# A change to a kernel

A Trainium2 kernel in raw Bass. Each change is traced through the code before it is run; then its result is given, and at the end why.

## The inputs

From the reference program:

~~~python
kernel_name = 'mk_seq_preln_d1_jaxref_r4_a655c6'
~~~

The reference program's inputs, by name, type and shape:

~~~text
L0_attn_x: float32 [4, 512, 512]
L0_attn_Wq: float32 [512, 512]
L0_attn_bq: float32 [512]
L0_attn_Wk: float32 [512, 512]
L0_attn_bk: float32 [512]
L0_attn_Wv: float32 [512, 512]
L0_attn_bv: float32 [512]
L0_attn_Wbeta: float32 [512, 4]
L0_attn_bbeta: float32 [4]
L0_attn_Walpha: float32 [512, 4]
L0_attn_balpha: float32 [4]
L0_ffn_gate_W_packed: int32 [4096, 256]
L0_ffn_gate_scales: float32 [4096, 16]
L0_ffn_up_W_packed: int32 [4096, 256]
L0_ffn_up_scales: float32 [4096, 16]
L0_ffn_down_W_packed: int32 [512, 2048]
L0_ffn_down_scales: float32 [512, 128]
~~~

## The kernel

This version passes the check below. Parts that the changes do not touch are left out, as marked.

~~~python
from contextlib import ExitStack
import concourse.bass as bass
from concourse import mybir
F32 = mybir.dt.float32
F16 = mybir.dt.float16
I32 = mybir.dt.int32
ALU = mybir.AluOpType
ACT = mybir.ActivationFunctionType
NT = 16
NG = 8
NI = NG * 16
XS = 2.0 ** 9
QS = 2.0 ** 10
WS = 2.0 ** 8
IS = 2.0 ** -2
LS = 2.0 ** 8
CODE = WS * 2.0 ** 14
GK = 0.7978845608028654
CUB = 0.044715
class Waits:
    def __init__(self, eng):
        self.eng, self.seen = eng, {}
    def wait_ge(self, sem, value):
        if self.seen.get(sem.name, 0) < value:
            self.eng.wait_ge(sem, value)
            self.seen[sem.name] = value
class Banks:
    def __init__(self, ring):
        self.ring, self.turn, self.freed = ring, 0, {bank: [] for bank in range(8)}
    def take(self, pe, *free):
        bank = self.ring[self.turn % len(self.ring)]
        self.turn += 1
        for sem, value in self.freed[bank]:
            pe.wait_ge(sem, value)
        self.freed[bank] = free
        return bank
KQ = [(kind, h) for h in range(4) for kind in "kq"]
QKV_EARLY = ([(kind, 0, h) for kind in "kq" for h in range(4)] + [("v", 0, h) for h in range(3)]
             + [("k", 1, 0)])
QKV_FIRST = [("k", 1, 2), ("q", 1, 2), ("k", 1, 3), ("q", 1, 3)]
XP = [(0, 0), (1, 0), (0, 1)]
WORDER = {1: 0, 0: 4, 2: 8}
LA, BETA, CD, TD, W2B = 0, 5, 6, 7, 8
GS = 1.0 / (XS * WS)
G0 = 0
def fills(T):
    b, c = T // 4, T % 4
    out = [QKV_FIRST[c]] if b == 0 else []
    if b in (1, 2):
        out += [(kind, b + 1, h) for kind, h in KQ[2 * c:2 * c + 2]]
    if T + 3 < NT:
        out.append(("v", (T + 3) // 4, (T + 3) % 4))
    return out
def nth(i):
    return i + 1 if i < 32 else (i ^ 1) + 1
def on_pool(i):
    return 8 <= i < 15 and i != 11 or 32 <= i < NI - 2
ILO = {}
for _i in sorted(range(NI), key=nth):
    ILO[_i] = 1 + sum(on_pool(j) == on_pool(_i) for j in ILO)
PRODUCT = {name: n + 1 for n, name in enumerate(("P1", "P5", "P7", "P6", "P4", "P3", "P2"))}
COMBINED = {name: n + 1 for n, name in enumerate(("U2", "U3", "odd", "ends", "even"))}
def pair_base(kind, m, each):
    return each * (2 * (m - 16) + (kind == "up"))
def whi_count(k, nib):
    if k < 12:
        return 2 * k + nib + 1
    g, c = k // 6 - 2, k % 6
    return 24 + 10 * g + (1, 2 + nib, 4, 5 + nib, 7 + nib, 9 + nib)[c]
def wlo_count(k, nib):
    if k < 12:
        return 2 * k + nib + 1
    g, c = k // 6 - 2, k % 6
    return 24 + 6 * g + {0: 1, 2: 2, 4: 3 + nib, 5: 5 + nib}[c]
def pair_count(k):
    return 2 * (k // 6 - 2) + k % 6 // 2 + 1
def block_kernel(nc, x, wqkv, bqk, bv, wab, bab, codes, scales, out, cla):
    with ExitStack() as ctx:
        def sb(name, shape, dt):
            return ctx.enter_context(nc.sbuf_tensor(name, shape, dt))
        def sem(name):
            return ctx.enter_context(nc.semaphore(name))
        X1 = sb("X1", [128, NT, 512], F32)
        XT = sb("XT", [128, 2, 4, NT * 128], F16)
        WR0 = sb("WR0", [128, 2, 12, 512], F16)
        WR1 = sb("WR1", [128, 2, 12, 512], F16)
        REG = sb("REG", [128, 2, 2, 2048], F32)
# ... lines 88 to 94 left out
        bqk_s = sb("bqk_s", [128, 8], F32)
# ... lines 96 to 106 left out
        def two(ap):
            return ap.rearrange("p (s n) -> p s n", s=2)
# ... lines 109 to 119 left out
        WRX = bigA[:, :].bitcast(F16).rearrange("p (g a s k n) -> p g a s k n", g=2, a=2, s=3, k=2)
        R = [two(bigB[:, 512 * j:512 * j + 512]) for j in range(4)]
        GX = [two(bigD[:, 0:512].bitcast(F16)), two(bigD[:, 512:1024].bitcast(F16))]
        GX = [[two(half_set[:, a, :]) for a in range(2)] for half_set in GX]
# ... lines 124 to 126 left out
        def wide(kind, g, a, j):
            if kind == "up":
                return WRX[:, g % 2, a, j]
            return XT[:, a, 0:2, 512 * j + 256:512 * j + 512] if g % 2 else GX[j][a]
        s5b, tS = bigB[:, 0:256], bigB[:, 512:1024]
        wf2 = two(bigC[:, :])
        TB = [REG[:, b % 2, b // 2, :].bitcast(F16).rearrange("p (a t k n) -> p a t k n", a=2, t=4, k=2)
              for b in range(4)]
        WR = [WR0, WR1]
        wq = WR1[:, :, :, :].rearrange("p a m n -> p (a m n)").rearrange("p (a k n) -> p a k n", a=2, k=4)
        qT = REG[:, 0, :, :].rearrange("p b (h t) -> p b h t", h=4)
        kT = REG[:, 1, :, :].rearrange("p b (h t) -> p b h t", h=4)
        flat = vv[:, :, :].rearrange("p a n -> p (a n)")
        stage = WR0[:, :, :, :].rearrange("p a m n -> p (a m n)").bitcast(F32)
        wsrc = [stage[:, 2048 * j:2048 * j + 2048].rearrange("p (k n) -> p k n", k=4) for j in range(3)]
        ihl_r = flat[:, 0:2048].bitcast(F16).rearrange("p (s a t) -> p s a t", s=4, a=2)
        PS = [ctx.enter_context(nc.psum_tensor(f"ps{i}", [128, 512], F32)) for i in range(8)]
        def h4(ap):
            return ap.rearrange("p (h t) -> p h t", h=4)
        def tiles(ap, odd):
            return ap.rearrange("p k (u e n) -> p k u e n", u=2, e=2)[:, :, :, odd, :]
        def flat4(ap):
            return ap.rearrange("p (k u n) -> p k u n", k=2, u=2)
        def small4(i, T):
            return sm[:, i, 4 * T:4 * T + 4]
        def slot(i):
            n, j = i // 4, i % 4
            return ihl_r[:, j] if n >= 3 and n % 2 else ihl_s[:, j]
        def pair(i):
            return (PS[2], PS[3]) if i < 12 or i % 2 else (PS[4], PS[5])
        def half_bank(kind, name):
            first = 2 if kind == "gate" else 0
            j, o = {"P1": (first, 0), "P5": (first + 1, 0), "P7": (4, 0), "P6": (5, 0), "P4": (first + 1, 0),
                    "P3": (first, 256), "P2": (first, 0)}[name]
            return PS[j][:, o:o + 256]
        def place(k):
            return k % 2 if k < 12 else 0
        def loaded(k):
            return 32 * (k // 2 + 1 if k < 12 else k - 5)
        u16 = tb[:, :].bitcast(F16)
        s_x = [sem(f"s_in{b}") for b in range(7)]
        s_w = [sem(f"s_w{j}") for j in range(3)]
        s_const, s_out = sem("s_const"), sem("s_out")
        s_chunk = [sem(f"s_chunk{k}") for k in range(2)]
        s_setup = sem("s_setup")
        s_stat = {tag: sem(f"s_stat_{tag}") for tag in ("n1", "n2")}
        s_rstd = {tag: sem(f"s_rstd_{tag}") for tag in ("n1", "n2")}
        s_xh = {tag: sem(f"s_xh_{tag}") for tag in ("n1", "n2")}
        s_turn = {tag: sem(f"s_turn_{tag}") for tag in ("n1", "n2")}
        s_hi = {tag: sem(f"s_hi_{tag}") for tag in ("n1", "n2")}
        s_lo = {tag: sem(f"s_lo_{tag}") for tag in ("n1", "n2")}
        s_logit, s_wabh, s_wab, s_wqh, s_wql = (sem(n) for n in ("s_logit", "s_wabh", "s_wab", "s_wqh", "s_wql"))
        s_mm = {kind: sem(f"s_mm_{kind}") for kind in "qkv"}
        s_qkv = {kind: sem(f"s_{kind}") for kind in "qkv"}
# ... lines 181 to 191 left out
        s_dq, s_whi, s_wlo, s_wl1 = (sem(n) for n in ("s_dq", "s_whi", "s_wlo", "s_wl1"))
        s_chain, s_shi, s_wsum = (sem(n) for n in ("s_chain", "s_shi", "s_wsum"))
        s_R, s_T, s_thi, s_tlo = (sem(n) for n in ("s_R", "s_T", "s_thi", "s_tlo"))
        s_prod, s_snap, s_comb = sem("s_prod"), sem("s_snap"), sem("s_comb")
        def ilo(i):
            return (s_ilop if on_pool(i) else s_ilov), ILO[i]
        def x1(T):
            return (s_x1, 3 * (T // 4) + T % 4) if T % 4 else (s_yla, T + 1)
        bank_of = {}
        banks = Banks([0, 1, 5, 6, 7])
        block = ctx.enter_context(nc.Block())
        @block.tensor
        def _(eng):
            pe = Waits(eng)
            def turn(tag, T):
                s = T % 2
                pe.wait_ge(s_xh[tag], T + 1)
                if tag == "n1" and T == 0:
                    pe.wait_ge(s_setup, 4)
                bank = bank_of[tag, T] = banks.take(pe, (s_lo[tag], T + 1))
                for kt in range(4):
                    if tag == "n2":
                        src = xh[:, s, 256 * (kt // 2) + kt % 2:256 * (kt // 2) + 256:2]
                    else:
                        src = xh[:, s, 128 * kt:128 * kt + 128]
                    t = eng.transpose(PS[bank][:, 128 * kt:128 * kt + 128], src, ident[:, :])
                t.then_inc(s_turn[tag], 1)
            def logits(T):
                pe.wait_ge(s_hi["n1"], T + 1)
                pe.wait_ge(s_lo["n1"], T + 1)
                pe.wait_ge(s_wab, 1)
                n = 0
                for kt in range(4):
                    for xp, wp in XP:
                        mm = eng.matmul(PS[4][:, 8 * T:8 * T + 8], XT[:, xp, kt, 128 * T:128 * T + 128],
                                        wab_h[:, wp, kt, :], start=(n == 0), stop=(n == 11))
                        n += 1
                mm.then_inc(s_logit, 1)
            def qkv(kind, b, h):
                pe.wait_ge(s_hi["n1"], 4 * b + 4)
                pe.wait_ge(s_lo["n1"], 4 * b + 4)
                j, done = "qkv".index(kind), 4 * b + h + 1
                bank = bank_of[kind, b, h] = banks.take(pe, (s_qkv[kind], done))
                n = 0
                for kt in range(4):
                    pe.wait_ge(s_wqh, WORDER[j] + kt + 1)
                    pe.wait_ge(s_wql, WORDER[j] + kt + 1)
                    for xp, wp in XP:
                        xs = XT[:, xp, kt, 512 * b:512 * b + 512]
                        if kind == "v":
                            lhs, rhs = xs[:, 128 * h:128 * h + 128], wq[:, wp, kt, 1024:1536]
                        else:
                            o = 512 * j + 128 * h
                            lhs, rhs = wq[:, wp, kt, o:o + 128], xs
                        mm = eng.matmul(PS[bank][:, :], lhs, rhs, start=(n == 0), stop=(n == 11))
                        n += 1
                mm.then_inc(s_mm[kind], 1)
            def gates_sum():
                pe.wait_ge(s_gatea, 3)
                pe.wait_ge(s_gatev, 1)
                pe.wait_ge(s_setup, 6)
                for i, m in enumerate((upper, ones, lower)):
                    mm = eng.matmul(PS[4][:, 64 * i:64 * i + 64], m[:, :], sm[:, 0, :], start=True, stop=True)
                mm = eng.matmul(PS[4][0:64, 192:320], sm[:, 0, :], upper[:, :], start=True, stop=True)
                mm.then_inc(s_cum, 1)
            def decay(T):
                s = T % 2
                bank = bank_of["dec", T] = banks.take(pe, (s_dec, T + 1))
                pe.wait_ge(s_setup, 7)
                pe.wait_ge(s_lau, T + 1)
                eng.matmul(PS[bank][:, :], lower_h[:, :], lau[:, s, 0, :], start=True, stop=False)
                eng.matmul(PS[bank][:, :], lower_h[:, :], lau[:, s, 1, :], start=False, stop=True).then_inc(s_D, 1)
            def head(T):
                b, c = T // 4, T % 4
                pe.wait_ge(s_qkv["q"], 4 * b + 4)
                pe.wait_ge(s_qkv["k"], 4 * b + 4)
                free = [(s_ss, T + 1)] + ([(s_kw, 3 * b + c + 1)] if c < 3 else [])
                kn = bank_of["kn", T] = banks.take(pe, *free)
                for h in range(4):
                    t = eng.transpose(PS[kn][:, 128 * h:128 * h + 128],
                                      kT[:, b % 2, h, 128 * c:128 * c + 128], ident[:, :])
                t.then_inc(s_kn, 1)
                if T >= 1:
                    pe.wait_ge(s_attn, T)
                else:
                    pe.wait_ge(s_gatea, 6)
                    pe.wait_ge(s_cla, 2)
                for h in range(4):
                    mm = eng.matmul(PS[4][:, 128 * h:128 * h + 128], kT[:, b % 2, h, 128 * c:128 * c + 128],
                                    qT[:, b % 2, h, 128 * c:128 * c + 128], start=True, stop=True)
                mm.then_inc(s_S, 1)
            def mid(T):
                b, c = T // 4, T % 4
                pe.wait_ge(s_qkv["v"], T + 1)
                if c < 3:
                    dl = bank_of["dl", T] = banks.take(pe, (s_state, 3 * b + c + 1))
# ... lines 288 to 305 left out
            def weights(k, nib):
                pe.wait_ge(s_whi, whi_count(k, nib))
                if k >= 12 and k % 6 in (1, 3):
                    pe.wait_ge(s_wsum, pair_count(k))
                else:
                    pe.wait_ge(s_wlo, wlo_count(k, nib))
# ... lines 312 to 353 left out
                def comb(j):
                    return lambda wp, kt: wide(kind, g, wp, j)[:, kt, 128 * u:128 * u + 128]
                def left(k, o):
                    return lambda wp, kt: buf[:, wp, base + k + kt, o:o + 128]
                def toks(k, o):
                    return lambda xp, kt: XT[:, xp, k + kt, t0 + o:t0 + o + 256]
                def sums(t):
                    return lambda xp, kt: TB[b][:, xp, t, kt, :]
                def product(name, w, x):
                    n = 0
                    for kt in range(2):
                        for xp, wp in XP:
                            mm = eng.matmul(half_bank(kind, name), w(wp, kt), x(xp, kt), start=(n == 0), stop=(n == 5))
                            n += 1
                    mm.then_inc(s_prod, 1)
# ... lines 369 to 388 left out
                    pe.wait_ge(*ilo(4 * n + j))
                    for ip, wp in ((0, 0), (0, 1), (1, 0)):
                        mm = eng.matmul(PS[bank][:, :], ih[:, ip, 128 * tt:128 * tt + 128], buf[:, wp, 8 + j, :],
                                        start=(m == 0), stop=(m == 11))
                        m += 1
                mm.then_inc(s_dn, 1)
            for T in range(4):
                turn("n1", T)
            for T in range(4, NT):
                qkv(*QKV_EARLY[T - 4])
                turn("n1", T)
                logits(T - 4)
            qkv("q", 1, 0)
            for T in range(NT - 4, NT):
                logits(T)
            qkv("k", 1, 1)
            gates_sum()
            qkv("q", 1, 1)
            decay(0)
            for T in range(NT):
                i, fill = T - 4, fills(T)
                head(T)
# ... lines 411 to 445 left out
        def _(eng):
            ac = Waits(eng)
            def turn(tag, T):
                ac.wait_ge(s_turn[tag], T + 1)
                eng.copy(XT[:, 0, :, 128 * T:128 * T + 128], h4(PS[bank_of[tag, T]][:, :])).then_inc(s_hi[tag], 1)
            def weights_high(j, ks):
                ac.wait_ge(s_w[j], 16)
                for k in ks:
                    eng.mul(wq[:, 0, k, 512 * j:512 * j + 512], wsrc[j][:, k, :], QS).then_inc(s_wqh, 1)
            def project(kind, b, h):
                if kind == "q":
                    ac.wait_ge(s_const, 64)
                    ac.wait_ge(s_mm["q"], 4 * b + h + 1)
                    eng.activation(qT[:, b % 2, h, :], PS[bank_of["q", b, h]][:, :], ACT.Identity,
                                   bias=bqk_s[:, h:h + 1], scale=1.0 / (XS * QS)).then_inc(s_qkv["q"], 1)
            def gates():
                ac.wait_ge(s_gatev, 3)
                eng.activation(sm[:, 0, :], sm[:, 0, :], ACT.Exp).then_inc(s_gatea, 1)
                eng.activation(sm[:, 1, :], sm[:, 1, :], ACT.Exp).then_inc(s_gatea, 1)
                ac.wait_ge(s_gatev, 8)
                eng.activation(sm[:, 0, :], sm[:, 0, :], ACT.Ln).then_inc(s_gatea, 1)
                eng.activation(sm[:, 2, :], sm[:, 2, :], ACT.Ln).then_inc(s_gatea, 1)
                ac.wait_ge(s_gatea, 3)
                eng.mul(la_h[:, 0, :], sm[:, 0, :], LS).then_inc(s_gatea, 1)
                ac.wait_ge(s_cum, 1)
                eng.activation(sm[:, 6:9, :], PS[4][:, 0:192].rearrange("p (a n) -> p a n", a=3),
                               ACT.Exp).then_inc(s_gatea, 1)
            def decay(T):
                if T < 2:
                    ac.wait_ge(s_D, T + 1)
                    eng.activation(dec[:, T % 2, :], PS[bank_of["dec", T]][:, :], ACT.Exp,
                                   scale=1.0 / LS).then_inc(s_dec, 1)
                else:
                    ac.wait_ge(s_lau, T + 1)
                    ac.wait_ge(s_attn, T - 1)
                    eng.activation(dec[:, T % 2, :], rows[:, T % 2, :], ACT.Exp).then_inc(s_dec, 1)
            def norms_of_k(T):
                s, kn = T % 2, PS[bank_of["kn", T]]
                ac.wait_ge(s_kn, T + 1)
                if T >= 1:
                    ac.wait_ge(s_ss, T)
                if T >= 2:
                    ac.wait_ge(s_kscale, 4 * (T - 2) + 2)
                for h in range(4):
                    sq = eng.activation(junk[:, 128 * h:128 * h + 128], kn[:, 128 * h:128 * h + 128], ACT.Square,
                                        accum_out=kn_s[:, s, 0, h:h + 1])
                sq.then_inc(s_ss, 1)
            def square(i, pg):
                if i >= 2:
                    ac.wait_ge(*ilo(i - 2))
                eng.activation(fw[:, i % 2, :], pg, ACT.Square, scale=CUB ** 0.5 * GS).then_inc(s_sq, 1)
            def tanh(i):
                w = fw[:, i % 2, :]
                ac.wait_ge(s_pp, nth(i))
                eng.activation(w, w, ACT.Tanh, scale=GK * GS).then_inc(s_tanh, 1)
            def gelu(i, pg):
                if i >= 2:
                    ac.wait_ge(*ilo(i - 2))
                eng.activation(fw[:, i % 2, :], pg, ACT.Gelu_apprx_tanh, scale=GS).then_inc(s_gelu, 1)
            def inter_high(i):
                n = i // 4
                ac.wait_ge(s_inter, nth(i))
                before = n - 1 if n < 3 else (2 if n == 4 else (n - 2 if n > 4 else -1))
                if before >= 0:
                    ac.wait_ge(s_dn, 4 * before + 4)
                if n == 3:
                    ac.wait_ge(s_yl, NT)
                eng.copy(slot(i)[:, 0, :], fw[:, i % 2, :]).then_inc(s_ihi, 1)
            def act_tile(i):
                pg = pair(i)[0][:, :]
                ac.wait_ge(s_gu["gate"], i + 1)
                if i < G0:
                    square(i, pg)
                    tanh(i)
                else:
                    gelu(i, pg)
                inter_high(i)
            def dq_mul(k):
                g, buf = k // 6, WR[k // 6 % 2]
                for nib in range(2):
                    ac.wait_ge(s_dq, 6 * k + 5 + nib)
                    if g == 0:
                        ac.wait_ge(s_wql, 12)
                    if g == 1:
                        ac.wait_ge(s_mm["v"], 16)
                    if g >= 2:
                        ac.wait_ge(s_dn, 16 * (g - 1))
                    eng.copy(buf[:, 0, 2 * (k % 6) + nib, :], wf[:, nib, :]).then_inc(s_whi, 1)
            def dq_first(k):
                base, buf = k % 6 * 2, WR[k // 6 % 2]
                ac.wait_ge(s_dq, 6 * k + 6)
                ac.wait_ge(s_dn, 16 * (k // 6 - 1))
                eng.copy(tiles(buf[:, 0, base:base + 2, :], 0), tiles(wf[:, :, :], 0)).then_inc(s_whi, 1)
            def dq_second(k):
                base, buf = k % 6 * 2, WR[k // 6 % 2]
                for nib in range(2):
                    ac.wait_ge(s_dq, 6 * k + 5 + nib)
                    eng.copy(buf[:, 0, base + nib, :], wf2[:, nib, :]).then_inc(s_whi, 1)
            def dequant(k):
                if k >= 12 and k % 6 < 4:
                    (dq_second if k % 2 else dq_first)(k)
                else:
                    dq_mul(k)
            def dq_sums(k):
                g, base = k // 6, k % 6 // 2 * 4
                kind = "up" if base else "gate"
                a11, a21, a12 = tiles(wf[:, :, :], 0), tiles(wf[:, :, :], 1), tiles(wf2, 0)
                def high(j):
                    return wide(kind, g, 0, j).rearrange("p k (u n) -> p k u n", u=2)
                ac.wait_ge(s_chain, 4 * pair_count(k))
                for src, hi in ((a21, tiles(WR[g % 2][:, 0, base:base + 2, :], 1)), (a11, high(0)),
                                (flat4(tS), high(1)), (a12, high(2))):
                    eng.copy(hi, src).then_inc(s_shi, 1)
            def token_sums(b):
                ac.wait_ge(s_T, 4 * b + 4)
                ac.wait_ge(s_yg, 12)
                for t, q in enumerate((0, 3, 1, 2)):
                    eng.copy(TB[b][:, 0, t], R[q]).then_inc(s_thi, 1)
# ... lines 564 to 574 left out
                if kind == "up":
                    ac.wait_ge(s_comb, pair_base("gate", m, 5) + COMBINED["ends"])
                elif m > 16:
                    ac.wait_ge(s_comb, pair_base("up", m - 1, 5) + COMBINED["ends"])
                ac.wait_ge(s_prod, pair_base(kind, m, 7) + PRODUCT["P5"])
                eng.copy(s5b, half_bank(kind, "P5")).then_inc(s_snap, 1)
            for T in range(4):
                if T == 3:
                    weights_high(1, range(3))
                if T >= 1:
                    turn("n1", T - 1)
            turn("n1", 3)
            weights_high(1, [3])
            ac.wait_ge(s_const, 64)
            eng.mul(wab_h[:, 0, :, :], wab_f[:, :, :], QS).then_inc(s_wabh, 1)
            for T in range(4, NT):
                if T > 4:
                    project(*QKV_EARLY[T - 5])
                if T in (5, 9):
                    weights_high(0 if T == 5 else 2, range(4))
                turn("n1", T)
            gates()
            project("q", 1, 0)
            decay(0)
            project("q", 1, 1)
            dk = 0
# ... lines 601 to 648 left out
        def _(eng):
            dv = Waits(eng)
            def stats(tag, T):
                s = T % 2
                if tag == "n1":
                    dv.wait_ge(s_x[(0, 4, 5, 6)[T] if T < 4 else T // 4], 16)
                else:
                    dv.wait_ge(*x1(T))
                eng.bn_stats(bst[:, s, :], X1[:, T, :]).then_inc(s_stat[tag], 1)
                dv.wait_ge(s_stat[tag], 2 * T + 1)
                eng.bn_aggr(mv[:, s, :], bst[:, s, :]).then_inc(s_stat[tag], 1)
            def apply(tag, T):
                s = T % 2
                dv.wait_ge(s_rstd[tag], 2 * T + 2)
                if T >= 2:
                    dv.wait_ge(s_turn[tag], T - 1)
                elif tag == "n2":
                    dv.wait_ge(s_turn["n1"], NT - 1 + T)
                eng.tensor_scalar(xh[:, s, :], X1[:, T, :], mv[:, s, 0:1], rs[:, s, 1:2], ALU.subtract,
                                  ALU.mult).then_inc(s_xh[tag], 1)
            def turn_low(tag, T):
                hi, lo = (XT[:, a, :, 128 * T:128 * T + 128] for a in range(2))
                dv.wait_ge(s_hi[tag], T + 1)
                eng.tensor_tensor(lo, h4(PS[bank_of[tag, T]][:, :]), hi, ALU.subtract).then_inc(s_lo[tag], 1)
            def weights_low(j, ks):
                dv.wait_ge(s_w[j], 16)
                for k in ks:
                    hi, lo = (wq[:, a, k, 512 * j:512 * j + 512] for a in range(2))
                    dv.wait_ge(s_wqh, WORDER[j] + k + 1)
                    eng.scalar_tensor_tensor(lo, wsrc[j][:, k, :], QS, hi, ALU.mult, ALU.subtract).then_inc(s_wql, 1)
            def project(kind, b, h):
                f, done = 1.0 / (XS * QS), 4 * b + h + 1
                if kind == "v":
                    dv.wait_ge(s_const, 64)
                    dv.wait_ge(s_mm["v"], done)
                    if b >= 1:
                        dv.wait_ge(s_yl, done - 4)
                    eng.scalar_tensor_tensor(vv[:, h, :], PS[bank_of["v", b, h]][:, :], f, bvb[:, :], ALU.mult,
                                             ALU.add).then_inc(s_qkv["v"], 1)
                elif kind == "k":
                    dv.wait_ge(s_const, 64)
                    dv.wait_ge(s_mm["k"], done)
                    eng.tensor_scalar(kT[:, b % 2, h, :], PS[bank_of["k", b, h]][:, :], f, bqk_s[:, 4 + h:5 + h],
                                      ALU.mult, ALU.add).then_inc(s_qkv["k"], 1)
            def S(i):
                return sm[:, i, :].rearrange("p (t h) -> p t h", h=4)
            def gates():
                za, zb = z[:, :, 0:4], z[:, :, 4:8]
                dv.wait_ge(s_logit, NT)
                eng.scalar_tensor_tensor(
                    z[:, :, :], PS[4][:, 0:128].rearrange("p (t g) -> p t g", g=8), 1.0 / (XS * QS),
                    babb[:, :].unsqueeze(1).broadcast_to([128, NT, 8]), ALU.mult, ALU.add).then_inc(s_gatev, 1)
                dv.wait_ge(s_gatev, 1)
                eng.tensor_scalar(S(0), za, -1.0, 80.0, ALU.mult, ALU.min).then_inc(s_gatev, 1)
                eng.scalar_tensor_tensor(S(1), zb, -1.0, zb, ALU.mult, ALU.min).then_inc(s_gatev, 1)
                dv.wait_ge(s_gatea, 2)
                eng.tensor_scalar(sm[:, 0, :], sm[:, 0, :], 1.0, None, ALU.add).then_inc(s_gatev, 1)
                eng.tensor_scalar(sm[:, 2, :], sm[:, 1, :], 1.0, None, ALU.add).then_inc(s_gatev, 1)
                dv.wait_ge(s_gatev, 5)
                eng.reciprocal(sm[:, 0, :], sm[:, 0, :]).then_inc(s_gatev, 1)
                eng.tensor_scalar(sm[:, 3, :], sm[:, 2, :], -1.0, None, ALU.add).then_inc(s_gatev, 1)
                dv.wait_ge(s_gatev, 7)
                eng.tensor_scalar(sm[:, 0, :], sm[:, 0, :], 1e-6, None, ALU.add).then_inc(s_gatev, 1)
                eng.tensor_scalar(sm[:, 4, :], sm[:, 3, :], 0.0, None, ALU.is_equal).then_inc(s_gatev, 1)
                eng.tensor_scalar(sm[:, 3, :], sm[:, 3, :], 1e-9, None, ALU.max).then_inc(s_gatev, 1)
                dv.wait_ge(s_gatev, 10)
                eng.reciprocal(sm[:, 3, :], sm[:, 3, :]).then_inc(s_gatev, 1)
                dv.wait_ge(s_gatea, 4)
                dv.wait_ge(s_gatev, 11)
                eng.tensor_tensor(sm[:, 2, :], sm[:, 2, :], sm[:, 3, :], ALU.mult).then_inc(s_gatev, 1)
                dv.wait_ge(s_gatev, 12)
                eng.tensor_tensor(sm[:, 2, :], sm[:, 2, :], sm[:, 4, :], ALU.add).then_inc(s_gatev, 1)
                dv.wait_ge(s_gatev, 13)
                eng.tensor_tensor(sm[:, 2, :], sm[:, 2, :], sm[:, 1, :], ALU.mult).then_inc(s_gatev, 1)
                dv.wait_ge(s_gatev, 14)
                eng.scalar_tensor_tensor(S(5), zb, 0.0, S(2), ALU.max, ALU.add).then_inc(s_gatev, 1)
                dv.wait_ge(s_gatea, 6)
                eng.tensor_copy(cla_t, PS[4][0:64, 192:320]).then_inc(s_cla, 1)
                eng.tensor_copy(sm[:, 1, :], PS[4][:, 0:64]).then_inc(s_cla, 1)
                dv.wait_ge(s_gatev, 15)
                eng.tensor_tensor(sm[:, 8, :], sm[:, 8, :], sm[:, 5, :], ALU.mult).then_inc(s_gatev, 1)
# ... lines 730 to 777 left out
            def gelu_in(i, pg):
                w = fw[:, i % 2, :]
                dv.wait_ge(s_sq, nth(i))
                eng.scalar_tensor_tensor(w, w, 1.0, pg, ALU.add, ALU.mult).then_inc(s_pp, 1)
            def gelu_out(i, pg):
                w = fw[:, i % 2, :]
                dv.wait_ge(s_tanh, nth(i))
                eng.scalar_tensor_tensor(w, w, 1.0, pg, ALU.add, ALU.mult).then_inc(s_wg, 1)
                dv.wait_ge(s_wg, nth(i))
            def inter(i, pu):
                w, f = fw[:, i % 2, :], (0.5 * GS * GS if i < G0 else GS) * IS
                if i >= G0:
                    dv.wait_ge(s_gelu, nth(i) - G0)
                eng.scalar_tensor_tensor(w, w, f, pu, ALU.mult, ALU.mult).then_inc(s_inter, 1)
            def inter_low(i):
                if not on_pool(i):
                    ih = slot(i)
                    dv.wait_ge(s_ihi, nth(i))
                    eng.tensor_tensor(ih[:, 1, :], fw[:, i % 2, :], ih[:, 0, :], ALU.subtract).then_inc(s_ilov, 1)
            def act_tile(i):
                pg, pu = pair(i)
                if i < G0:
                    gelu_in(i, pg[:, :])
                    gelu_out(i, pg[:, :])
                dv.wait_ge(s_gu["up"], i + 1)
                inter(i, pu[:, :])
                inter_low(i)
            def gather(n, tt):
                T = 4 * (n % 4) + tt
                dv.wait_ge(s_dn, 4 * n + tt + 1)
                eng.scalar_tensor_tensor(X1[:, T, :], PS[bank_of["dn", n, tt]][:, :], 1.0 / (WS * IS), X1[:, T, :],
                                         ALU.mult, ALU.add).then_inc(s_ev, 1)
            def dq_bits(k):
                s = place(k)
                dv.wait_ge(s_chunk[s], loaded(k))
                eng.scalar_tensor_tensor(raw[s], raw[s], 12, raw[s], ALU.logical_shift_left,
                                         ALU.bitwise_or).then_inc(s_dq, 1)
                dv.wait_ge(s_dq, 6 * k + 1)
                eng.tensor_scalar(tb[:, :], raw[s], 9, 0x0E000E00, ALU.logical_shift_left,
                                  ALU.bitwise_and).then_inc(s_dq, 1)
                eng.tensor_scalar(raw[s], raw[s], 12, -0x7FFF8000, ALU.logical_shift_left,
                                  ALU.bitwise_and).then_inc(s_dq, 1)
                dv.wait_ge(s_dq, 6 * k + 3)
                eng.tensor_tensor(tb[:, :], tb[:, :], raw[s], ALU.bitwise_or).then_inc(s_dq, 1)
# ... lines 822 to 842 left out
            def token_sums(b):
                dv.wait_ge(s_R, 4 * b + 4)
                for n, (out, x, y) in enumerate(((0, 1, 0), (1, 3, 1), (3, 3, 0), (2, 2, 3))):
                    if n:
                        dv.wait_ge(s_T, 4 * b + n)
                    eng.tensor_tensor(R[out], R[x], R[y], ALU.subtract).then_inc(s_T, 1)
            def combine(kind, m):
                v, at = vals[kind], pair_base(kind, m, 5)
# ... lines 851 to 863 left out
                eng.tensor_tensor(v[:, :, 256:512], v[:, :, 256:512], s5b.unsqueeze(1).broadcast_to([128, 2, 256]),
                                  ALU.add).then_inc(s_comb, 1)
                dv.wait_ge(s_comb, at + 4)
                dv.wait_ge(s_prod, prod + PRODUCT["P2"])
                eng.tensor_tensor(v[:, 0, :], v[:, 0, :], PS[2 if kind == "gate" else 0][:, :],
                                  ALU.add).then_inc(s_comb, 1)
            for T in range(4):
                stats("n1", T)
                if T >= 1:
                    apply("n1", T - 1)
                if T >= 2:
                    turn_low("n1", T - 2)
            apply("n1", 3)
            weights_low(1, [0])
            turn_low("n1", 2)
            turn_low("n1", 3)
            weights_low(1, [1, 2, 3])
            dv.wait_ge(s_const, 64)
            dv.wait_ge(s_wabh, 1)
            eng.scalar_tensor_tensor(wab_h[:, 1, :, :], wab_f[:, :, :], QS, wab_h[:, 0, :, :], ALU.mult,
                                     ALU.subtract).then_inc(s_wab, 1)
            stats("n1", 4)
            for T in range(4, NT):
                if T + 1 < NT:
                    stats("n1", T + 1)
                apply("n1", T)
                if T > 4:
                    project(*QKV_EARLY[T - 5])
                if 5 <= T < 8:
                    weights_low(0, [[0, 1], [2], [3]][T - 5])
                if 9 <= T < 11:
                    weights_low(2, [2 * T - 18, 2 * T - 17])
                turn_low("n1", T)
            project(*QKV_EARLY[11])
            gates()
            project("k", 1, 1)
            dq_bits(0)
            dk = 0
            for T in range(NT):
                i, fill = T - 4, fills(T)
                if T >= 1:
                    apply("n2", T - 1)
# ... lines 906 to 982 left out
        def _(eng):
            pl = Waits(eng)
            def norm_scale(tag, T):
                s = T % 2
                pl.wait_ge(s_stat[tag], 2 * T + 2)
                eng.tensor_scalar(rs[:, s, 0:1], mv[:, s, 1:2], 1e-5, XS ** -2, ALU.add,
                                  ALU.mult).then_inc(s_rstd[tag], 1)
                pl.wait_ge(s_rstd[tag], 2 * T + 1)
                eng.tensor_tensor(rs[:, s, 1:2], rs[:, s, 0:1], half[:, 0:1], ALU.pow).then_inc(s_rstd[tag], 1)
            def gates():
                pl.wait_ge(s_gatea, 5)
                eng.tensor_scalar(lau_t[:, :], sm[:, 0, :], LS, None, ALU.mult).then_inc(s_gatep, 1)
                pl.wait_ge(s_gatep, 1)
                eng.tensor_tensor(la_h[:, 1, :], lau_t[:, :], la_h[:, 0, :], ALU.subtract).then_inc(s_gatep, 1)
            def decay_rows(T):
                pl.wait_ge(s_gatep, 2)
                pl.wait_ge(s_setup, 5)
                if T < 2:
                    for p in range(2):
                        last = eng.tensor_tensor(
                            h4(lau[:, T, p, :]), upper[:, :].unsqueeze(1).broadcast_to([128, 4, 128]),
                            la_h[:, p, 4 * T:4 * T + 4].unsqueeze(2).broadcast_to([128, 4, 128]), ALU.mult)
                    last.then_inc(s_lau, 1)
                else:
                    row = h4(rows[:, T % 2, :])
                    pl.wait_ge(s_rows[T % 2], 16 * (T // 2))
                    pl.wait_ge(s_cla, 2)
                    eng.tensor_tensor(row, row, small4(1, T).unsqueeze(2).broadcast_to([128, 4, 128]),
                                      ALU.subtract).then_inc(s_lau, 1)
            def decay_mask(T):
                s = T % 2
                pl.wait_ge(s_dec, T + 1)
                eng.affine_select(out=h4(dec[:, s, :]), in_=h4(dec[:, s, :]), compare_op=ALU.is_ge, fill=0.0,
                                  base=0, pattern=[[0, 4], [1, 128]], channel_multiplier=-1).then_inc(s_mask, 1)
            def head(T):
                b, c, s = T // 4, T % 4, T % 2
                pl.wait_ge(s_ss, T + 1)
                pl.wait_ge(s_gatev, 16)
                if T >= 2 and (T - 2) % 4 < 3:
                    pl.wait_ge(s_kw, 3 * ((T - 2) // 4) + (T - 2) % 4 + 1)
                eng.tensor_scalar(kn_s[:, s, 1, :], kn_s[:, s, 0, :], 1e-24, None, ALU.max).then_inc(s_kscale, 1)
                pl.wait_ge(s_kscale, 4 * T + 1)
                eng.tensor_tensor(kn_s[:, s, 2, :], kn_s[:, s, 1, :], half[:, :], ALU.pow).then_inc(s_kscale, 1)
                pl.wait_ge(s_kscale, 4 * T + 2)
                eng.tensor_tensor(kn_s[:, s, 4, :], kn_s[:, s, 2, :], small4(W2B, T), ALU.mult).then_inc(s_kscale, 1)
                eng.tensor_tensor(kn_s[:, s, 3, :], kn_s[:, s, 2, :], small4(BETA, T), ALU.mult).then_inc(s_kscale, 1)
                if T >= 1:
                    norm_scale("n2", T - 1)
                pl.wait_ge(s_mask, T + 1)
                pl.wait_ge(s_kscale, 4 * T + 4)
                eng.tensor_tensor(h4(dec[:, s, :]), h4(dec[:, s, :]),
                                  kn_s[:, s, 3, :].unsqueeze(2).broadcast_to([128, 4, 128]),
                                  ALU.mult).then_inc(s_decw, 1)
            def inter_low(i):
                if on_pool(i):
                    ih = slot(i)
                    pl.wait_ge(s_ihi, nth(i))
                    eng.tensor_tensor(ih[:, 1, :], fw[:, i % 2, :], ih[:, 0, :], ALU.subtract).then_inc(s_ilop, 1)
# ... lines 1041 to 1074 left out
                def split(j):
                    return [wide(kind, g, a, j).rearrange("p k (u n) -> p k u n", u=2) for a in range(2)]
# ... lines 1077 to 1082 left out
            def token_sums(b):
                quad = [(0, 0), (0, 256), (2, 0), (2, 256)]
                pl.wait_ge(s_hi["n2"], 4 * b + 4)
                pl.wait_ge(s_lo["n2"], 4 * b + 4)
                pl.wait_ge(s_yl, NT)
                pl.wait_ge(s_attn, NT)
                if b:
                    pl.wait_ge(s_tlo, 4 * b)
                for q, (k, o) in enumerate(quad):
                    hi, lo = (XT[:, a, k:k + 2, 512 * b + o:512 * b + o + 256] for a in range(2))
                    eng.tensor_tensor(R[q], hi, lo, ALU.add).then_inc(s_R, 1)
            def token_low(b):
                for t, q in enumerate((0, 3, 1, 2)):
                    pl.wait_ge(s_thi, 4 * b + t + 1)
                    eng.tensor_tensor(TB[b][:, 1, t], R[q], TB[b][:, 0, t], ALU.subtract).then_inc(s_tlo, 1)
            eng.memset(ident[:, :], 0.0).then_inc(s_setup, 1)
            eng.memset(ones[:, :], 1.0).then_inc(s_setup, 1)
# ... lines 1100 to 1105 left out
            eng.affine_select(out=lower[:, :], in_=ones[:, :], compare_op=ALU.is_gt, fill=0.0,
                              base=0, pattern=[[-1, 128]], channel_multiplier=1).then_inc(s_setup, 1)
            pl.wait_ge(s_setup, 6)
            eng.tensor_scalar(lower_h[:, :], lower[:, :], 1.0, None, ALU.mult).then_inc(s_setup, 1)
            for T in range(NT):
                norm_scale("n1", T)
            gates()
            decay_rows(0)
            decay_rows(1)
            decay_mask(0)
            dk = 0
            for T in range(NT):
                head(T)
# ... lines 1119 to 1157 left out
        def _(eng):
# ... lines 1159 to 1162 left out
            def load_x(b):
                eng.dma_start(X1[:, 4 * b:4 * b + 4, :], xv[b]).then_inc(s_x[b], 16)
            def load_w(j):
                eng.dma_start(wsrc[j], wv[:, :, 512 * j:512 * j + 512].rearrange("k p n -> p k n")).then_inc(s_w[j], 16)
            def load_chunk(k):
                s = place(k)
                if k >= 2:
                    sp.wait_ge(s_dq, 6 * (k - 2 if k <= 12 else k - 1) + 6)
                eng.dma_start(raw[s], codes[k // 6, k % 6]).then_inc(s_chunk[s], 16)
                src = scales[k // 6, k % 6]
                rep = bass.AP(src.tensor, src.offset, [[512, 8], [0, 16], [1, 512]])
                eng.dma_start(scl[s], rep).then_inc(s_chunk[s], 16)
            def load_rows(T):
                if T >= 4:
                    sp.wait_ge(s_dec, T - 1)
                else:
                    sp.wait_ge(s_D, T - 1)
                eng.dma_start(rows[:, T % 2, :], cla[512 * T:512 * T + 512].unsqueeze(0).broadcast_to([128, 512])
                              ).then_inc(s_rows[T % 2], 16)
            for T in range(4):
                eng.dma_start(X1[:, T, :], xv[0, :, T, :]).then_inc(s_x[(0, 4, 5, 6)[T]], 16)
            load_w(1)
            eng.dma_start(wab_f[:, :, :], wab.rearrange("(k p) n -> p k n", p=128)).then_inc(s_const, 16)
            eng.dma_start(bqk_s[:, :], bqk).then_inc(s_const, 16)
            eng.dma_start(bvb[:, :], bv.broadcast_to([128, 512])).then_inc(s_const, 16)
            eng.dma_start(babb[:, :], bab.broadcast_to([128, 8])).then_inc(s_const, 16)
            load_x(1)
            load_w(0)
            load_w(2)
            load_x(2)
            load_x(3)
            load_chunk(0)
            load_chunk(1)
            sp.wait_ge(s_cla, 1)
            eng.dma_start(cla.rearrange("(r c) -> r c", c=128), cla_t).then_inc(s_clout, 16)
# ... lines 1198 to 1213 left out
def kernel(**inputs):
# ... lines 1215 to 1219 left out
    def gu_codes(w):
        return w[n].T.reshape(2, 128, 8, 512).transpose(2, 0, 1, 3)
    def gu_scales(w):
        return w[n].T.reshape(2, 8, 8, 512).transpose(2, 0, 1, 3)
# ... lines 1224 to 1239 left out
    args = [nc.dram_tensor(k, v.shape, mybir.dt.from_np(v.dtype), kind="ExternalInput").ap() for k, v in arrays.items()]
    out = nc.dram_tensor("y", (2048, 512), F32, kind="ExternalOutput").ap()
    cla = nc.dram_tensor("cla", (8192,), F32).ap()
# ... lines 1243 to 1246 left out
~~~

## The check

Each version is built for the chip and then run in the instruction-level simulator with its race detector on. The run must end, and the outputs must be finite and agree with the reference within bounds. A version can fail by a data race, a semaphore race, a deadlock, NaN or inf, wrong values, a read of memory that it has not written, or a refusal by the build. The simulator fills memory that was never written with NaN and refuses most reads of bytes that still belong to an earlier tile.

## Change 1, to the kernel above

~~~diff
--- before.py
+++ after.py
@@ -35,11 +35,10 @@
         self.freed[bank] = free
         return bank
 KQ = [(kind, h) for h in range(4) for kind in "kq"]
-QKV_EARLY = ([(kind, 0, h) for kind in "kq" for h in range(4)] + [("v", 0, h) for h in range(3)]
-             + [("k", 1, 0)])
+QKV_EARLY = [(kind, 0, h) for kind in "kq" for h in range(4)]
 QKV_FIRST = [("k", 1, 2), ("q", 1, 2), ("k", 1, 3), ("q", 1, 3)]
 XP = [(0, 0), (1, 0), (0, 1)]
-WORDER = {1: 0, 0: 4, 2: 8}
+WORDER = {2: 0, 1: 4, 0: 8}
 LA, BETA, CD, TD, W2B = 0, 5, 6, 7, 8
 GS = 1.0 / (XS * WS)
 G0 = 0
@@ -48,7 +47,9 @@
     out = [QKV_FIRST[c]] if b == 0 else []
     if b in (1, 2):
         out += [(kind, b + 1, h) for kind, h in KQ[2 * c:2 * c + 2]]
-    if T + 3 < NT:
+    if T == 0:
+        out.insert(0, ("k", 1, 1))
+    elif T + 3 < NT:
         out.append(("v", (T + 3) // 4, (T + 3) % 4))
     return out
 def nth(i):
@@ -166,6 +167,8 @@
         u16 = tb[:, :].bitcast(F16)
         s_x = [sem(f"s_in{b}") for b in range(7)]
         s_w = [sem(f"s_w{j}") for j in range(3)]
+        s_wv = [sem(f"s_wv{k}") for k in range(4)]
+        s_k0, s_wqlp, s_wqs = sem("s_k0"), sem("s_wqlp"), sem("s_wqs")
         s_const, s_out = sem("s_const"), sem("s_out")
         s_chunk = [sem(f"s_chunk{k}") for k in range(2)]
         s_setup = sem("s_setup")
@@ -195,6 +198,10 @@
         s_prod, s_snap, s_comb = sem("s_prod"), sem("s_snap"), sem("s_comb")
         def ilo(i):
             return (s_ilop if on_pool(i) else s_ilov), ILO[i]
+        def evicted(kind, b, h):
+            if kind == "k":
+                return (s_qkv["k"], 4 * b + h - 3) if b else (s_k0, h + 1)
+            return s_qkv[kind], 4 * b + h + 1
         def x1(T):
             return (s_x1, 3 * (T // 4) + T % 4) if T % 4 else (s_yla, T + 1)
         bank_of = {}
@@ -228,14 +235,18 @@
                         n += 1
                 mm.then_inc(s_logit, 1)
             def qkv(kind, b, h):
-                pe.wait_ge(s_hi["n1"], 4 * b + 4)
-                pe.wait_ge(s_lo["n1"], 4 * b + 4)
-                j, done = "qkv".index(kind), 4 * b + h + 1
-                bank = bank_of[kind, b, h] = banks.take(pe, (s_qkv[kind], done))
+                needed = 4 * b + h + 1 if kind == "v" else 4 * b + 4
+                pe.wait_ge(s_hi["n1"], needed)
+                pe.wait_ge(s_lo["n1"], needed)
+                j = "qkv".index(kind)
+                bank = bank_of[kind, b, h] = banks.take(pe, evicted(kind, b, h))
                 n = 0
                 for kt in range(4):
                     pe.wait_ge(s_wqh, WORDER[j] + kt + 1)
-                    pe.wait_ge(s_wql, WORDER[j] + kt + 1)
+                    if kind == "q":
+                        pe.wait_ge(s_wqlp, kt + 1)
+                    else:
+                        pe.wait_ge(s_wql, WORDER[j] + kt + 1)
                     for xp, wp in XP:
                         xs = XT[:, xp, kt, 512 * b:512 * b + 512]
                         if kind == "v":
@@ -264,7 +275,7 @@
             def head(T):
                 b, c = T // 4, T % 4
                 pe.wait_ge(s_qkv["q"], 4 * b + 4)
-                pe.wait_ge(s_qkv["k"], 4 * b + 4)
+                pe.wait_ge(*evicted("k", b, 3))
                 free = [(s_ss, T + 1)] + ([(s_kw, 3 * b + c + 1)] if c < 3 else [])
                 kn = bank_of["kn", T] = banks.take(pe, *free)
                 for h in range(4):
@@ -392,16 +403,20 @@
                                         start=(m == 0), stop=(m == 11))
                         m += 1
                 mm.then_inc(s_dn, 1)
-            for T in range(4):
+            for T in (0, 2):
                 turn("n1", T)
+                turn("n1", T + 1)
+                qkv("v", 0, T)
+                qkv("v", 0, T + 1)
             for T in range(4, NT):
-                qkv(*QKV_EARLY[T - 4])
+                if T - 4 < len(QKV_EARLY):
+                    qkv(*QKV_EARLY[T - 4])
                 turn("n1", T)
                 logits(T - 4)
             qkv("q", 1, 0)
             for T in range(NT - 4, NT):
                 logits(T)
-            qkv("k", 1, 1)
+            qkv("k", 1, 0)
             gates_sum()
             qkv("q", 1, 1)
             decay(0)
@@ -449,15 +464,23 @@
                 ac.wait_ge(s_turn[tag], T + 1)
                 eng.copy(XT[:, 0, :, 128 * T:128 * T + 128], h4(PS[bank_of[tag, T]][:, :])).then_inc(s_hi[tag], 1)
             def weights_high(j, ks):
-                ac.wait_ge(s_w[j], 16)
                 for k in ks:
-                    eng.mul(wq[:, 0, k, 512 * j:512 * j + 512], wsrc[j][:, k, :], QS).then_inc(s_wqh, 1)
+                    if j == 0:
+                        ac.wait_ge(s_wqs, k + 1)
+                    else:
+                        ac.wait_ge(s_wv[k] if j == 2 else s_w[j], 16)
+                    eng.mul(wq[:, 0, k, 512 * j:512 * j + 512], wsrc[j][:, k, :], QS if j else 1.0).then_inc(s_wqh, 1)
             def project(kind, b, h):
                 if kind == "q":
                     ac.wait_ge(s_const, 64)
                     ac.wait_ge(s_mm["q"], 4 * b + h + 1)
                     eng.activation(qT[:, b % 2, h, :], PS[bank_of["q", b, h]][:, :], ACT.Identity,
                                    bias=bqk_s[:, h:h + 1], scale=1.0 / (XS * QS)).then_inc(s_qkv["q"], 1)
+                elif kind == "k" and b == 0:
+                    ac.wait_ge(s_const, 64)
+                    ac.wait_ge(s_mm["k"], h + 1)
+                    eng.activation(kT[:, 0, h, :], PS[bank_of["k", 0, h]][:, :], ACT.Identity,
+                                   bias=bqk_s[:, 4 + h:5 + h], scale=1.0 / (XS * QS)).then_inc(s_k0, 1)
             def gates():
                 ac.wait_ge(s_gatev, 3)
                 eng.activation(sm[:, 0, :], sm[:, 0, :], ACT.Exp).then_inc(s_gatea, 1)
@@ -525,7 +548,8 @@
                 for nib in range(2):
                     ac.wait_ge(s_dq, 6 * k + 5 + nib)
                     if g == 0:
-                        ac.wait_ge(s_wql, 12)
+                        ac.wait_ge(s_wql, 8)
+                        ac.wait_ge(s_wqlp, 4)
                     if g == 1:
                         ac.wait_ge(s_mm["v"], 16)
                     if g >= 2:
@@ -578,20 +602,19 @@
                     ac.wait_ge(s_comb, pair_base("up", m - 1, 5) + COMBINED["ends"])
                 ac.wait_ge(s_prod, pair_base(kind, m, 7) + PRODUCT["P5"])
                 eng.copy(s5b, half_bank(kind, "P5")).then_inc(s_snap, 1)
-            for T in range(4):
-                if T == 3:
-                    weights_high(1, range(3))
-                if T >= 1:
-                    turn("n1", T - 1)
-            turn("n1", 3)
-            weights_high(1, [3])
+            weights_high(2, [0, 1])
+            turn("n1", 0)
+            weights_high(2, [2, 3])
+            for T in range(1, 4):
+                turn("n1", T)
             ac.wait_ge(s_const, 64)
             eng.mul(wab_h[:, 0, :, :], wab_f[:, :, :], QS).then_inc(s_wabh, 1)
+            weights_high(1, range(4))
             for T in range(4, NT):
-                if T > 4:
+                if 0 <= T - 5 < len(QKV_EARLY):
                     project(*QKV_EARLY[T - 5])
-                if T in (5, 9):
-                    weights_high(0 if T == 5 else 2, range(4))
+                if T in (6, 7):
+                    weights_high(0, [2 * T - 12, 2 * T - 11])
                 turn("n1", T)
             gates()
             project("q", 1, 0)
@@ -671,8 +694,8 @@
                 dv.wait_ge(s_hi[tag], T + 1)
                 eng.tensor_tensor(lo, h4(PS[bank_of[tag, T]][:, :]), hi, ALU.subtract).then_inc(s_lo[tag], 1)
             def weights_low(j, ks):
-                dv.wait_ge(s_w[j], 16)
                 for k in ks:
+                    dv.wait_ge(s_wv[k] if j == 2 else s_w[j], 16)
                     hi, lo = (wq[:, a, k, 512 * j:512 * j + 512] for a in range(2))
                     dv.wait_ge(s_wqh, WORDER[j] + k + 1)
                     eng.scalar_tensor_tensor(lo, wsrc[j][:, k, :], QS, hi, ALU.mult, ALU.subtract).then_inc(s_wql, 1)
@@ -685,7 +708,7 @@
                         dv.wait_ge(s_yl, done - 4)
                     eng.scalar_tensor_tensor(vv[:, h, :], PS[bank_of["v", b, h]][:, :], f, bvb[:, :], ALU.mult,
                                              ALU.add).then_inc(s_qkv["v"], 1)
-                elif kind == "k":
+                elif kind == "k" and b >= 1:
                     dv.wait_ge(s_const, 64)
                     dv.wait_ge(s_mm["k"], done)
                     eng.tensor_scalar(kT[:, b % 2, h, :], PS[bank_of["k", b, h]][:, :], f, bqk_s[:, 4 + h:5 + h],
@@ -867,17 +890,23 @@
                 dv.wait_ge(s_prod, prod + PRODUCT["P2"])
                 eng.tensor_tensor(v[:, 0, :], v[:, 0, :], PS[2 if kind == "gate" else 0][:, :],
                                   ALU.add).then_inc(s_comb, 1)
-            for T in range(4):
-                stats("n1", T)
-                if T >= 1:
-                    apply("n1", T - 1)
-                if T >= 2:
-                    turn_low("n1", T - 2)
+            stats("n1", 0)
+            stats("n1", 1)
+            apply("n1", 0)
+            apply("n1", 1)
+            weights_low(2, [0, 1])
+            turn_low("n1", 0)
+            weights_low(2, [2, 3])
+            turn_low("n1", 1)
+            stats("n1", 2)
+            stats("n1", 3)
+            apply("n1", 2)
             apply("n1", 3)
-            weights_low(1, [0])
+            project("v", 0, 0)
             turn_low("n1", 2)
             turn_low("n1", 3)
-            weights_low(1, [1, 2, 3])
+            weights_low(1, [0, 1, 2, 3])
+            project("v", 0, 1)
             dv.wait_ge(s_const, 64)
             dv.wait_ge(s_wabh, 1)
             eng.scalar_tensor_tensor(wab_h[:, 1, :, :], wab_f[:, :, :], QS, wab_h[:, 0, :, :], ALU.mult,
@@ -887,16 +916,11 @@
                 if T + 1 < NT:
                     stats("n1", T + 1)
                 apply("n1", T)
-                if T > 4:
-                    project(*QKV_EARLY[T - 5])
-                if 5 <= T < 8:
-                    weights_low(0, [[0, 1], [2], [3]][T - 5])
-                if 9 <= T < 11:
-                    weights_low(2, [2 * T - 18, 2 * T - 17])
+                if T < 6:
+                    project("v", 0, T - 2)
                 turn_low("n1", T)
-            project(*QKV_EARLY[11])
             gates()
-            project("k", 1, 1)
+            project("k", 1, 0)
             dq_bits(0)
             dk = 0
             for T in range(NT):
@@ -989,6 +1013,13 @@
                                   ALU.mult).then_inc(s_rstd[tag], 1)
                 pl.wait_ge(s_rstd[tag], 2 * T + 1)
                 eng.tensor_tensor(rs[:, s, 1:2], rs[:, s, 0:1], half[:, 0:1], ALU.pow).then_inc(s_rstd[tag], 1)
+            def weights_low(k):
+                hi, lo = (wq[:, a, k, 0:512] for a in range(2))
+                pl.wait_ge(s_wqh, WORDER[0] + k + 1)
+                eng.tensor_tensor(lo, wsrc[0][:, k, :], hi, ALU.subtract).then_inc(s_wqlp, 1)
+            def weights_scaled(k):
+                pl.wait_ge(s_w[0], 16)
+                eng.tensor_scalar(wsrc[0][:, k, :], wsrc[0][:, k, :], QS, None, ALU.mult).then_inc(s_wqs, 1)
             def gates():
                 pl.wait_ge(s_gatea, 5)
                 eng.tensor_scalar(lau_t[:, :], sm[:, 0, :], LS, None, ALU.mult).then_inc(s_gatep, 1)
@@ -1109,6 +1140,12 @@
             eng.tensor_scalar(lower_h[:, :], lower[:, :], 1.0, None, ALU.mult).then_inc(s_setup, 1)
             for T in range(NT):
                 norm_scale("n1", T)
+                if T in (4, 5):
+                    weights_scaled(2 * T - 8)
+                    weights_scaled(2 * T - 7)
+                if T in (7, 8):
+                    weights_low(2 * T - 14)
+                    weights_low(2 * T - 13)
             gates()
             decay_rows(0)
             decay_rows(1)
@@ -1181,6 +1218,9 @@
                               ).then_inc(s_rows[T % 2], 16)
             for T in range(4):
                 eng.dma_start(X1[:, T, :], xv[0, :, T, :]).then_inc(s_x[(0, 4, 5, 6)[T]], 16)
+                if T == 1:
+                    for k in range(4):
+                        eng.dma_start(wsrc[2][:, k, :], wv[k, :, 1024:1536]).then_inc(s_wv[k], 16)
             load_w(1)
             eng.dma_start(wab_f[:, :, :], wab.rearrange("(k p) n -> p k n", p=128)).then_inc(s_const, 16)
             eng.dma_start(bqk_s[:, :], bqk).then_inc(s_const, 16)
@@ -1188,7 +1228,6 @@
             eng.dma_start(babb[:, :], bab.broadcast_to([128, 8])).then_inc(s_const, 16)
             load_x(1)
             load_w(0)
-            load_w(2)
             load_x(2)
             load_x(3)
             load_chunk(0)
~~~

### Trace

1. The diff, hunk by hunk.
- QKV_EARLY shrinks to eight entries (k then q of block 0). WORDER becomes v, k, q.
- fills(0) gives (k,1,1), (k,1,2); `v` fills start at T=1.
- New semaphores: s_wv[0..3], s_k0, s_wqlp, s_wqs. New helper `evicted`.
- PE: `qkv` waits per token tile for v, and on s_wqlp for q; bank frees use `evicted`; `head` waits on it. v of block 0 moves into the first turns; (k,1,0) replaces (k,1,1) before gates_sum.
- ACT: new weight order, unit scale for j=0, eviction of k block 0 into kT. `dq_mul` waits 8 and 4 instead of 12.
- DVE: new startup order, no q weights, no k of block 0.
- Pool: scales wsrc[0] in place, then forms the q low halves.
- SP: four DMAs for wsrc[2] replace load_w(2).

2. Do the weight counters match their order? ACT runs j=2 (counts 1–4), j=1 (5–8), j=0 (9–12), which is WORDER {2:0,1:4,0:8}. s_wql comes from DVE alone: j=2 gives 1–4, j=1 gives 5–8. s_wqlp comes from Pool alone, 1–4. PE for k at kt=0 waits s_wql 5, for q waits s_wqh 9 and s_wqlp 1, for v waits 1 and 1. All are reachable and name the right slice.

3. In-place scaling of wsrc[0]. Pool waits `pl.wait_ge(s_w[0], 16)`, writes wsrc[0][:, k], and raises s_wqs. ACT waits `s_wqs, k + 1` and multiplies by 1.0. Pool's `weights_low` waits s_wqh 9+k, which ACT raises only after s_wqs k+1, so Pool's own write-then-read also has a completed semaphore behind it. The value is hi = f16(1024w), lo = 1024w − hi: the same product, as 1024 is a power of two. Operands are SBUF only, so Pool may touch them.

4. Split wsrc[2] load. `wv[k, :, 1024:1536]` is [128,512], matching wsrc[2][:, k, :]. Each k has its own semaphore reaching 16, and both ACT and DVE wait `s_wv[k]`. Floats 4096–6143 of WR0 belong to this j alone, and no printed access touches them earlier.

5. Is WR0 overwritten too early by dequantisation? Readers of the stage are ACT (all j), DVE (j=2,1) and Pool (j=0). `dq_mul` for g=0 waits s_wql 8 and s_wqlp 4, covering DVE and Pool; the latter implies s_wqh 12, covering ACT. The dequantised low-half writers are left out.

6. Ring banks 0,1,5,6,7, with takes run by hand: t0:0, t1:1, v0:5, v1:6, t2:7, t3:0 (lo 1), v2:1 (lo 2), v3:5 (v 1), k00:6 (v 2), t4:7 (lo 3), k01:0 (lo 4), t5:1 (v 3), k02:5 (v 4), t6:6 (k0 1), k03:7 (lo 5), t7:0 (k0 2), q00:1 (lo 6), t8:5 (k0 3), q01:6 (lo 7), t9:7 (k0 4), q02:0 (lo 8), t10:1 (q 1), q03:5 (lo 9), t11:6 (q 2), t12:7, t13:0 (q 3), t14:1, t15:5 (q 4), q10:6, k10:7, q11:0, dec0:1, kn0:5. Each free condition names the last reader of that bank, so PE cannot meet a DVE or ACT reader there.

7. Can the startup deadlock? DVE does stats and apply 0 and 1, then needs s_wqh 1,2 (ACT's first work). turn_low 0 needs ACT turn 0, then weights 3,4 follow. PE v0 and v1 need lo 1, lo 2 and s_wql 4; all precede DVE's `project("v", 0, 0)`. apply 2 and 3 need s_turn 1 and 2, already raised. t2 and t3 need xh 3 and 4, issued before that projection. v3 needs v 1: supplied. k00 needs v 2, which DVE gives after weights_low(1), needing s_wqh 8; ACT reaches that after turn 3 and the constants. SP has no wait before these loads. This part ends freely.

8. Middle trips. t5 needs v 3, from DVE at T=4 after apply 4. k02 needs v 4, from DVE at T=5 before turn_low 5. t6 needs k0 1, from ACT at T=5 before its turn 5. At T=6 ACT waits s_wqs 1,2; Pool gives them after norm_scale(4), and 3,4 after norm_scale(5), both fed by stats DVE has issued.

Pool after norm_scale(7) waits s_wqh 10, from ACT at T=6; after norm_scale(8) it waits 12, from ACT at T=7 after k02. DVE issues stats 8 before turn_low 7, and apply 7 needs only norm_scale(7), which precedes Pool's stall. No cycle. q00 at T=8 then finds s_wqlp 4.

9. Last trips. ACT evicts k03 at T=8 (t9 needs k0 4) and q00–q03 at T=9–12; t10, t11, t13 and t15 need q 1–4, each raised before the ACT turn that follows. PE k10 precedes gates_sum, and DVE evicts it after gates. No DVE gates wait needs k10 evicted; the first retaker of bank 7 waits s_qkv k 1, which DVE raises next.

10. k counters. DVE now gives 12 increments for blocks 1–3; `4 * b + h - 3` yields 1 for (1,0) and 12 for (3,3). Block 0 gives s_k0 1–4 on ACT. s_mm["k"] still counts blocks in sequence, (1,0) being 5, equal to `done`. For T=0 the fills hold (1,1), (1,2), numbers 6 and 7; (1,3) follows at T=2. Heads 0 and 4 wait s_k0 4 and s_qkv k 4. Uses of s_qkv["k"] in the left-out lines cannot be judged.

11. Does DVE's later k of block 2 race ACT's write in kT[:, 0]? PE head(0) waits s_k0 4, and block 2's matmuls come after head(3) on PE. The Trainium skill's TensorE page says MATMULs start and complete in program order, so s_mm["k"] 9 follows both the ACT write and PE's reads. Closed.

12. v of block 0. v(0,h) reads only XT columns 128h to 128h+127, and waits hi and lo h+1. vv[:, h] is written earlier than before; its printed alias ihl_r is first used for n=3, behind s_yl 16. v(1,0) still waits s_yl 1, and s_qkv["v"] still counts tiles in order, so mid(T)'s wait of T+1 holds.

13. xh, mv and rs reuse. apply 2 and 3 wait s_turn 1 and 2 for the xh slots. Is mv slot 0 overwritten by stats 2 too soon? apply 0 stands earlier on DVE than the bn_stats of stats 2, which raises s_stat 5, and bn_aggr waits for that 5 before it writes mv; apply 0 itself waited s_rstd 2, so Pool's read is done. Pool's rewrite of rs slot 0 waits s_stat 6, raised by instructions after apply 0. The same holds at 3, 4 and 5.

14. ACT's k eviction uses Identity with a [128,1] bias at columns 4+h, loaded under s_const 64, and reads PSUM after s_mm["k"]; this is legal on ACT and is the same affine as DVE computed.

15. Weighing: no printed line yields a fault. The riskiest access is Pool's in-place scaling with ACT and Pool reading it back, closed by `ac.wait_ge(s_wqs, k + 1)` and `pl.wait_ge(s_wqh, WORDER[0] + k + 1)`. The residual risk is an unseen wait on the old s_wql or s_qkv["k"] counts. The forecast is that it passes.

Verdict before the run: it passes the check (chance of passing: 88 in 100).

### Result

The version passed the check. It also gave the right result on a Trainium2 chip.

## Why change 1 passed

A near version deadlocked:

~~~text
DeadlockException: Deadlock detected!
simulate(): machine quiescent with 38 timeline(s) still parked — deadlock:
  core 0 I-10303: parked on SemWait { wait: SyncWait { sync_type: semaphore, id: 130, ant_name: Some("s_hi_n1"), wait_mode: sem_ge_imm, wait_value: Some(9), wait_reg: None }, receive_overhead_ns: 7 }
  core 0 I-13470: parked on SemWait { wait: SyncWait { sync_type: semaphore, id: 122, ant_name: Some("s_stat_n1"), wait_mode: sem_ge_imm, wait_value: Some(22), wait_reg: None }, receive_overhead_ns: 35 }
[cut]
~~~

From that version to this one:

~~~diff
--- before.py
+++ after.py
@@ -49,5 +49,5 @@
         out += [(kind, b + 1, h) for kind, h in KQ[2 * c:2 * c + 2]]
     if T == 0:
-        out.append(("k", 1, 0))
+        out.insert(0, ("k", 1, 1))
     elif T + 3 < NT:
         out.append(("v", (T + 3) // 4, (T + 3) % 4))
@@ -417,5 +417,5 @@
             for T in range(NT - 4, NT):
                 logits(T)
-            qkv("k", 1, 1)
+            qkv("k", 1, 0)
             gates_sum()
             qkv("q", 1, 1)
@@ -614,6 +614,6 @@
                 if 0 <= T - 5 < len(QKV_EARLY):
                     project(*QKV_EARLY[T - 5])
-                if 5 <= T < 9:
-                    weights_high(0, [T - 5])
+                if T in (6, 7):
+                    weights_high(0, [2 * T - 12, 2 * T - 11])
                 turn("n1", T)
             gates()
@@ -921,5 +921,5 @@
                 turn_low("n1", T)
             gates()
-            project("k", 1, 1)
+            project("k", 1, 0)
             dq_bits(0)
             dk = 0
@@ -1141,8 +1141,10 @@
             for T in range(NT):
                 norm_scale("n1", T)
-                if 4 <= T < 8:
-                    weights_scaled(T - 4)
-                if 7 <= T < 11:
-                    weights_low(T - 7)
+                if T in (4, 5):
+                    weights_scaled(2 * T - 8)
+                    weights_scaled(2 * T - 7)
+                if T in (7, 8):
+                    weights_low(2 * T - 14)
+                    weights_low(2 * T - 13)
             gates()
             decay_rows(0)
~~~

The easiest break is q00's need for all four q low halves. At T=8 PE issues `qkv("q", 0, 0)` before `turn("n1", 8)`, and its kt=3 step waits `pe.wait_ge(s_wqlp, kt + 1)`, value 4.

In the passing version `if T in (7, 8):` places the fourth Pool `weights_low` right after norm_scale(8). That needs stats 8, which DVE issues at T=7, and s_wqh 12, which ACT's `if T in (6, 7):` raises before its turn 7. Neither depends on turn 8.

The near version's `if 7 <= T < 11:` put weights_low(3) after norm_scale(10), which waits s_stat_n1 22. DVE issues stats 10 at T=9, after turn_low(8); that waits s_hi_n1 9, hence ACT turn 8, hence PE turn 8, queued behind q00. So q00 waits on Pool, Pool on DVE, DVE on ACT and ACT on PE.

The message prints exactly the waits 22 and 9. It names no engines, so Pool's norm_scale(10) and DVE's turn_low(8) are likely, though logits(8) is ruled out for 9: it follows turn 12, which needs stats 10. The rule comes from the code: each engine's in-order program and its waits. Pool's regrouping breaks the cycle. ACT's regrouping alone would leave weights_low(3) behind norm_scale(10) (not run).

The trace in hindsight. Step 8 decided it: Pool's low halves follow norm_scale(7) and norm_scale(8), whose stats come before the turns that could stall, so q00 gets s_wqlp 4. Step 15 ranked the in-place scaling as riskiest, while the near version broke on this chain.

Step 8 has one false word: "apply 7 needs only norm_scale(7)". The code also has `dv.wait_ge(s_turn[tag], T - 1)`, value 6; PE's turn 5 supplies it, so the conclusion stands. The bank run of step 6 and the counts of steps 2 and 10 recount correctly.

Steps 5, 10 and 11 rest partly on left-out lines: the low-half writers, other waits on s_qkv["k"], and where fills are issued. The pass, and the right result on the chip, show no failure from these in the runs made.

To carry over. When weight preparation moves into another engine's per-tile loop, check for each group of parts that the last part's place in that loop does not wait, through any engine's program order, on a turn which the consuming engine issues only after using that part (the stats of tile 8 do not; those of tile 10 wait on turn 8).
